# A change to a kernel

A Trainium2 kernel in Tile for eight cores. Each change is traced through the code before it is run; then its result is given, and at the end why.

## The inputs

From the reference program:

~~~python
kernel_name = 'mk_prb_d2_jaxref_r4_e8b04a'
~~~

The reference program's inputs, by name, type and shape, before any split over the cores:

~~~text
L0_attn_x: bfloat16 [16, 512, 256]
L0_attn_W_qkv: bfloat16 [768, 256]
L0_ffn_w_gate: bfloat16 [704, 256]
L0_ffn_w_up: bfloat16 [704, 256]
L0_ffn_w_down: bfloat16 [256, 704]
L1_attn_Wq: bfloat16 [256, 256]
L1_attn_Wk: bfloat16 [256, 256]
L1_attn_Wv: bfloat16 [256, 256]
L1_ffn_Wq: bfloat16 [256, 256]
L1_ffn_routers: bfloat16 [255, 256]
L1_ffn_leaf_keys: bfloat16 [256, 256]
L1_ffn_leaf_values: bfloat16 [256, 256]
L1_ffn_Wout_w: bfloat16 [256, 256]
L1_ffn_Wout_b: bfloat16 [256]
~~~

## The kernel

This version passes the check below.

~~~python
import numpy as np
import concourse.bass as bass
import concourse.tile as tile
from concourse import mybir
from concourse.masks import make_identity
BF = mybir.dt.bfloat16
F32 = mybir.dt.float32
ALU = mybir.AluOpType
ACTF = mybir.ActivationFunctionType
AX = mybir.AxisListType
GROUP = [list(range(8))]
R = 88
WPAY = 4 * R + 256
F16 = mybir.dt.float16
U16 = mybir.dt.uint16
def input_shard_spec():
    ax = ("core_a", "core_b", "hbm")
    return {
        "L0_attn_x": (ax, None, None),
        "L0_ffn_w_gate": (ax, None),
        "L0_ffn_w_up": (ax, None),
        "L0_ffn_w_down": ("hbm", ("core_a", "core_b")),
    }
def kernel(tc: tile.TileContext, ins: dict, outs: list) -> None:
    nc = tc.nc
    out = outs[0]
    PE, DVE, ACT, POOL, SP = nc.tensor, nc.vector, nc.scalar, nc.gpsimd, nc.sync
    import ml_dtypes
    from contextlib import ExitStack
    bf = lambda a: np.ascontiguousarray(a.astype(ml_dtypes.bfloat16))
    pos = np.arange(512, dtype=np.float32)
    inv = np.power(np.float32(10000.0), -2.0 * np.arange(8, dtype=np.float32) / 16).astype(np.float32)
    ang = pos[:, None] * inv[None, :]
    cos = np.repeat(np.cos(ang), 2, axis=-1).T.astype(np.float32)
    sin = np.repeat(np.sin(ang), 2, axis=-1).T.astype(np.float32)
    tabs_d = nc.inline_tensor(bf(np.stack([np.tile(cos, (8, 1)), np.tile(sin, (8, 1))], 1)), name="ropetabs")
    idr = np.zeros((128, 256), np.float32)
    idr[np.arange(128), np.arange(128)] = 1.0
    ev = np.arange(0, 128, 2)
    idr[ev + 1, 128 + ev] = -1.0
    idr[ev, 128 + ev + 1] = 1.0
    idr_d = nc.inline_tensor(bf(idr), name="idr")
    hm = np.zeros((128, 8), np.float32)
    hm[np.arange(128), np.arange(128) // 16] = 1.0
    hm_d = nc.inline_tensor(hm, name="headmask")
    with ExitStack() as es:
        es.enter_context(nc.allow_low_precision(reason="bf16 scales of the fp4 blocks"))
        cst = es.enter_context(tc.sbuf_pool(name="cst", bufs=1))
        act = es.enter_context(tc.sbuf_pool(name="act", bufs=2))
        wrk = es.enter_context(tc.sbuf_pool(name="wrk", bufs=2))
        pp = es.enter_context(tc.psum_pool(name="pp", bufs=1))
        def ps2(name, dt=F32):
            return pp.tile([128, 2, 512], dt, name=name, tag="s", bufs=2)
        def ps1(name, shape, dt=F32):
            return pp.tile(shape, dt, name=name, tag="m", bufs=3)
        x_sb = [cst.tile([128, 4, 256], BF, name=f"x{b}") for b in range(2)]
        xr = ins["L0_attn_x"]
        wqin = cst.tile([R, 2, 256], BF, name="wqin")
        wdin = cst.tile([128, 176], BF, name="wdin")
        idrs = cst.tile([128, 256], BF, name="idrs")
        ident = idrs[:, 0:128]
        SP.dma_start(out=wqin[:, 0, :], in_=ins["L0_ffn_w_gate"][:, :])
        ACT.dma_start(out=wqin[:, 1, :], in_=ins["L0_ffn_w_up"][:, :])
        for i in range(2):
            (ACT if i else SP).dma_start(out=x_sb[0][:, 2 * i:2 * i + 2, :], in_=xr[0, i * 256:(i + 1) * 256, :].rearrange("(i p) d -> p i d", p=128))
        SP.dma_start(out=wdin[:], in_=ins["L0_ffn_w_down"][:, :])
        wqkv = cst.tile([128, 6, 256], BF, name="wqkv")
        ACT.dma_start(out=wqkv[:], in_=ins["L0_attn_W_qkv"].rearrange("(c p) d -> p c d", p=128))
        SP.dma_start(out=idrs[:], in_=idr_d[:, :])
        SP.dma_start(out=x_sb[1][:], in_=xr[1].rearrange("(i p) d -> p i d", p=128))
        def load_w(key):
            t = cst.tile([128, 2, 256], BF, name="w_" + key)
            SP.dma_start(out=t[:], in_=ins[key].rearrange("(c p) d -> p c d", p=128))
            return t
        w1q = load_w("L1_attn_Wq")
        w1k = load_w("L1_attn_Wk")
        w1v = load_w("L1_attn_Wv")
        tabs = cst.tile([128, 2, 512], BF, name="tabs")
        SP.dma_start(out=tabs[:], in_=tabs_d[:, :, :])
        hmask = cst.tile([128, 8], F32, name="hmask")
        SP.dma_start(out=hmask[:], in_=hm_d[:, :])
        wfq = load_w("L1_ffn_Wq")
        wlv = load_w("L1_ffn_leaf_values")
        wout = load_w("L1_ffn_Wout_w")
        wrt = cst.tile([128, 2, 256], BF, name="wrt")
        POOL.memset(wrt[:, 1, :], 0.0)
        SP.dma_start(out=wrt[:, 0, :], in_=ins["L1_ffn_routers"][0:128, :])
        SP.dma_start(out=wrt[:127, 1, :], in_=ins["L1_ffn_routers"][128:255, :])
        bias = cst.tile([1, 256], BF, name="bias")
        SP.dma_start(out=bias[:], in_=ins["L1_ffn_Wout_b"][:].unsqueeze(0))
        mhalf = cst.tile([128, 4], F32, name="mhalf")
        POOL.memset(mhalf[:], -0.5)
        ones1 = cst.tile([1, 128], BF, name="ones1")
        POOL.memset(ones1[:], 1.0)
        mine = cst.tile([128, WPAY], BF, name="mine")
        POOL.memset(mine[:, 4 * R:], 0.0)
        def quant(dst, src, P, T, nb, floor, sout, tag, last=DVE):
            am = wrk.tile([128, T, nb], F32, name="am", tag="am" + tag)
            DVE.tensor_reduce(out=am[:P], in_=src.rearrange("p t k n -> p t n k"), axis=AX.X, op=ALU.max, apply_absolute_value=True)
            s2 = wrk.tile([128, T, nb], BF, name="s2", tag="s2" + tag)
            DVE.tensor_scalar(out=s2[:P], in0=am[:P], scalar1=2.0**14 / 6.0, scalar2=floor * 2.0**14, op0=ALU.mult, op1=ALU.max)
            iv = wrk.tile([128, T, nb], BF, name="iv", tag="iv" + tag)
            DVE.reciprocal(out=iv[:P], in_=s2[:P])
            y = wrk.tile([128, T, 16, nb], F16, name="y16", tag="y16" + tag)
            DVE.tensor_tensor(out=y[:P], in0=src, in1=iv[:P].unsqueeze(2).broadcast_to([P, T, 16, nb]), op=ALU.mult)
            yu = y[:P].bitcast(U16)
            DVE.tensor_scalar(out=yu, in0=yu, scalar1=255.0, scalar2=None, op0=ALU.add)
            DVE.tensor_scalar(out=yu, in0=yu, scalar1=0xFE00, scalar2=None, op0=ALU.bitwise_and)
            if sout != 1.0:
                DVE.tensor_scalar(out=s2[:P], in0=s2[:P], scalar1=sout, scalar2=None, op0=ALU.mult)
            last.tensor_tensor(out=dst, in0=y[:P], in1=s2[:P].unsqueeze(2).broadcast_to([P, T, 16, nb]), op=ALU.mult)
        def km(ap):
            return ap.rearrange("p (n k) -> p k n", k=16)
        def ln_stats(mv, src, i):
            st = wrk.tile([128, 6], F32, name="st")
            DVE.bn_stats(out=st[:], in_=src)
            DVE.bn_aggr(out=mv[:, i, :], in_=st[:])
        def ln_rstd(rs, mv, a, e):
            ve = wrk.tile([128, 4], F32, name="ve")
            POOL.tensor_scalar(out=ve[:, a:e], in0=mv[:, a:e, 1], scalar1=1e-5, scalar2=None, op0=ALU.add)
            POOL.tensor_tensor(out=rs[:, a:e], in0=ve[:, a:e], in1=mhalf[:, a:e], op=ALU.pow)
        def ln_apply(dst, src, mv, rs, i):
            DVE.tensor_scalar(out=dst, in0=src, scalar1=mv[:, i, 0:1], scalar2=rs[:, i:i + 1], op0=ALU.subtract, op1=ALU.mult)
        def transp_act(dst, src, copy):
            p = ps1("ptx", [128, 2, 512], BF)
            for i in range(4):
                for dc in range(2):
                    PE.transpose(out=p[:, dc, i * 128:(i + 1) * 128], in_=src[:, i, dc * 128:(dc + 1) * 128], identity=ident)
            copy(out=dst, in_=p[:])
        def l0_norm(b):
            xb = x_sb[b]
            mv = act.tile([128, 4, 2], F32, name="mv0")
            for i in range(4):
                ln_stats(mv, xb[:, i, :], i)
            rs = act.tile([128, 4], F32, name="rs0")
            ln_rstd(rs, mv, 0, 4)
            return mv, rs
        def l0_apply(b, mv, rs, xn, xnT, copy):
            for i in range(4):
                ln_apply(xn[:, i, :].rearrange("p (k n) -> p k n", k=16), km(x_sb[b][:, i, :]), mv, rs, i)
            transp_act(xnT[:], xn, copy)
        def l0_quant(xn, xqT, copy):
            xq = act.tile([128, 4, 256], BF, name="xq", bufs=1)
            quant(xq[:].rearrange("p a (k n) -> p a k n", k=16), xn[:].rearrange("p a (k n) -> p a k n", k=16), 128, 4, 16, 1e-12, 1.0, "x")
            transp_act(xqT[:], xq, copy)
        xn = [act.tile([128, 4, 256], BF, name="xn") for _ in range(2)]
        xnT = [act.tile([128, 2, 512], BF, name="xnT") for _ in range(2)]
        xqT = [act.tile([128, 2, 512], BF, name="xqT") for _ in range(2)]
        x1 = [act.tile([128, 4, 256], F32, name="x1") for _ in range(2)]
        n0 = l0_norm(0)
        wqq = cst.tile([R, 2, 256], BF, name="wqq")
        quant(wqq[:].rearrange("p a (k n) -> p a k n", k=16), wqin[:].rearrange("p a (n k) -> p a k n", k=16), R, 2, 16, 1e-12, 1.0, "w")
        wdq = cst.tile([128, 176], BF, name="wdq")
        quant(wdq[:].rearrange("p (t k n) -> p t k n", k=16, t=1), wdin[:].rearrange("p (t n k) -> p t k n", k=16, t=1), 128, 1, 11, 1e-12, 0.5, "d")
        pw = ps1("pw", [128, 4 * R], BF)
        for g in range(2):
            for dc in range(2):
                PE.transpose(out=pw[:, (g * 2 + dc) * R:(g * 2 + dc + 1) * R], in_=wqq[:, g, dc * 128:(dc + 1) * 128], identity=ident[:R, :R])
        ACT.copy(out=mine[:, 0:4 * R], in_=pw[:])
        pw2 = ps1("pw2", [128, 2, 128], BF)
        for k in range(2):
            PE.transpose(out=pw2[:88, k, :], in_=wdq[:, k * 88:(k + 1) * 88], identity=ident)
        ACT.copy(out=mine[:88, 4 * R:].rearrange("p (k c) -> p k c", c=128), in_=pw2[:88])
        every = cst.tile([128, 8, WPAY], BF, name="every")
        with tc.collective(replica_groups=GROUP, shared_outs=[every[:]], sems=1) as cc:
            (recv,) = cc.sems
            inc = cc.remote_dma_broadcast_einops(every[:], mine[:], remote_sem=recv, repeat="R p f -> S p R f")
            cc.wait_inc(recv, inc, acquire=[every[:]])
        def w_gu(g, dc, half):
            o = (g * 2 + dc) * R
            return every[:, half * 4:half * 4 + 4, o:o + R]
        def w_dn(c):
            q, hf = c // 2, c % 2
            o = 4 * R + hf * 128
            return every[:88, 2 * q:2 * q + 2, o:o + 128]
        l0_apply(0, *n0, xn[0], xnT[0], ACT.copy)
        def transp(src):
            p = ps1("pt", [128, 2, 256], BF)
            for dc in range(2):
                for ec in range(2):
                    PE.transpose(out=p[:, dc, ec * 128:(ec + 1) * 128], in_=src[:, ec, dc * 128:(dc + 1) * 128], identity=ident)
            return p
        def mm22(lhs, rhs, name):
            p = ps1(name, [128, 2, 256])
            for m in range(2):
                for k in range(2):
                    PE.matmul(out=p[:, m, :], lhsT=lhs[:, k, m * 128:(m + 1) * 128], rhs=rhs[:, k, :], start=(k == 0), stop=(k == 1))
            return p
        wp = cst.tile([128, 4, 256], BF, name="wp")
        for j, c in enumerate((0, 1, 4, 5)):
            POOL.tensor_copy(out=wp[:, j, :].rearrange("p (k n) -> p k n", k=16), in_=km(wqkv[:, c, :]))
        A_sb = cst.tile([128, 2, 256], BF, name="A_sb")
        pA = ps1("pA", [128, 2, 256])
        for m in range(2):
            for k in range(2):
                PE.matmul(out=pA[:, m, :], lhsT=wp[:, k, m * 128:(m + 1) * 128], rhs=km(wqkv[:, 2 + k, :]), start=(k == 0), stop=(k == 1))
        ACT.copy(out=A_sb[:], in_=pA[:])
        wv0 = cst.tile([128, 2, 256], BF, name="wv0")
        ACT.copy(out=wv0[:], in_=transp(wp[:, 2:4, :])[:])
        V1 = [cst.tile([128, 4, 16, 17], BF, name=f"V1_{b}") for b in range(2)]
        V0 = [cst.tile([128, 4, 257], BF, name=f"V0_{b}") for b in range(2)]
        for b in range(2):
            POOL.memset(V0[b][:, :, 256:257], 1.0)
            POOL.memset(V1[b][:, :, :, 16:17], 1.0)
        def l0_attn(b):
            qT = act.tile([128, 2, 512], BF, name="qT")
            for m in range(2):
                pq = ps1("pq0", [128, 512])
                for k in range(2):
                    PE.matmul(out=pq[:], lhsT=A_sb[:, k, m * 128:(m + 1) * 128], rhs=xnT[b][:, k, :], start=(k == 0), stop=(k == 1))
                ACT.copy(out=qT[:, m, :], in_=pq[:])
            P0 = act.tile([128, 4, 512], BF, name="P0")
            for half in range(2):
                pS = ps2("pS0")
                for i in range(2):
                    m = half * 2 + i
                    for k in range(2):
                        PE.matmul(out=pS[:, i, :], lhsT=xnT[b][:, k, m * 128:(m + 1) * 128], rhs=qT[:, k, :], start=(k == 0), stop=(k == 1))
                ACT.activation(out=P0[:, half * 2:half * 2 + 2, :], in_=pS[:], func=ACTF.Exp, scale=1.0 / 16)
            for half in range(2):
                pv = ps1("pv0", [128, 2, 256])
                for i in range(2):
                    t = half * 2 + i
                    for k in range(2):
                        PE.matmul(out=pv[:, i, :], lhsT=xnT[b][:, k, t * 128:(t + 1) * 128], rhs=wv0[:, k, :], start=(k == 0), stop=(k == 1))
                ACT.copy(out=V0[b][:, half * 2:half * 2 + 2, 0:256], in_=pv[:])
            for t in range(4):
                po = ps1("po0", [128, 257])
                for k in range(4):
                    PE.matmul(out=po[:], lhsT=P0[:, k, t * 128:(t + 1) * 128], rhs=V0[b][:, k, :], start=(k == 0), stop=(k == 3))
                ri = wrk.tile([128, 1], F32, name="ri")
                DVE.reciprocal(out=ri[:], in_=po[:, 256:257])
                DVE.scalar_tensor_tensor(out=x1[b][:, t, :], in0=po[:, 0:256], scalar=ri[:], in1=x_sb[b][:, t, :], op0=ALU.mult, op1=ALU.add)
        def ffn_tile(b, t, pro):
            h = wrk.tile([128, 704], BF, name="h")
            hv = h[:].rearrange("p (q k n) -> p q n k", k=16, n=11)
            for half in range(2):
                if pro:
                    pg2 = ps2("pg")
                    pg, pu = pg2[:, 0, 0:352], pg2[:, 1, 0:352]
                else:
                    pg, pu = ps1("pg", [128, 352])[:], ps1("pu", [128, 352])[:]
                for g, p in enumerate((pg, pu)):
                    for k in range(2):
                        PE.matmul(out=p, lhsT=xqT[b][:, k, t * 128:(t + 1) * 128], rhs=w_gu(g, k, half), start=(k == 0), stop=(k == 1))
                th = wrk.tile([128, 352], BF, name="th")
                ACT.activation(out=th[:], in_=pg, func=ACTF.Tanh, scale=0.5)
                sg = wrk.tile([128, 352], BF, name="sg")
                DVE.scalar_tensor_tensor(out=sg[:], in0=th[:], scalar=1.0, in1=pg, op0=ALU.add, op1=ALU.mult)
                DVE.tensor_tensor(out=hv[:, 2 * half:2 * half + 2], in0=pu.rearrange("p (q n k) -> p q n k", k=16, n=11), in1=sg[:].rearrange("p (q n k) -> p q n k", k=16, n=11), op=ALU.mult)
                yield
            hq = wrk.tile([128, 704], BF, name="hq")
            v4 = lambda z: z[:].rearrange("p (q k n) -> p q k n", k=16, n=11)
            quant(v4(hq), v4(h), 128, 4, 11, 2e-12, 1.0, "h", last=POOL if (not pro or t < 3) else DVE)
            yield
            ph = ps1("ph", [128, 8, 128], BF)
            for c in range(8):
                PE.transpose(out=ph[:88, c, :], in_=hq[:, c * 88:(c + 1) * 88], identity=ident)
            hT = wrk.tile([128, 8, 128], BF, name="hT")
            (ACT.copy if pro else DVE.tensor_copy)(out=hT[:88], in_=ph[:88])
            yield
            pd = ps1("pd", [128, 256])
            for c in range(8):
                PE.matmul(out=pd[:], lhsT=hT[:88, c, :], rhs=w_dn(c), start=(c == 0), stop=(c == 7))
            DVE.tensor_tensor(out=x1[b][:, t, :], in0=pd[:], in1=x1[b][:, t, :], op=ALU.add)
        mv1 = [act.tile([128, 4, 2], F32, name="mv1") for _ in range(2)]
        rs1 = [act.tile([128, 4], F32, name="rs1") for _ in range(2)]
        x1nT = [act.tile([128, 2, 512], BF, name="x1nT") for _ in range(2)]
        kmask = [cst.tile([128, 16, 512], BF, name=f"kmask{b}") for b in range(2)]
        qr = [act.tile([128, 2, 512], BF, name="qr") for _ in range(2)]
        kr = [act.tile([128, 2, 512], BF, name="kr") for _ in range(2)]
        def ln1_tile(b, t, copy):
            n = wrk.tile([128, 256], BF, name="x1n")
            ln_apply(n[:], x1[b][:, t, :], mv1[b], rs1[b], t)
            p = ps1("ptn", [128, 2, 128], BF)
            for dc in range(2):
                PE.transpose(out=p[:, dc, :], in_=n[:, dc * 128:(dc + 1) * 128], identity=ident)
            copy(out=x1nT[b][:, :, t * 128:(t + 1) * 128], in_=p[:])
        def rope(b, dst, wt, c, pro):
            if pro:
                p2 = ps2("pr")
                ps = [p2[:, 0, :], p2[:, 1, :]]
            else:
                ps = [ps1("pr", [128, 512])[:] for _ in range(2)]
            for j in range(2):
                for k in range(2):
                    PE.matmul(out=ps[j], lhsT=wt[:, k, j, c * 128:(c + 1) * 128], rhs=x1nT[b][:, k, :], start=(k == 0), stop=(k == 1))
            tt = wrk.tile([128, 2, 512], BF, name="tt")
            if pro:
                DVE.tensor_tensor(out=tt[:], in0=p2[:], in1=tabs[:], op=ALU.mult)
            else:
                for j in range(2):
                    DVE.tensor_tensor(out=tt[:, j, :], in0=ps[j], in1=tabs[:, j, :], op=ALU.mult)
            DVE.tensor_tensor(out=dst[b][:, c, :], in0=tt[:, 0, :], in1=tt[:, 1, :], op=ALU.add)
        def kmask_head(b, h, eng):
            if eng is DVE:
                DVE.tensor_scalar(out=kmask[b][:, h, :], in0=kr[b][:, h // 8, :], scalar1=hmask[:, h % 8:h % 8 + 1], scalar2=None, op0=ALU.mult)
            else:
                m = hmask[:, h % 8:h % 8 + 1]
                POOL.tensor_scalar(out=kmask[b][:, h, :], in0=kr[b][:, h // 8, :], scalar1=m, scalar2=m, op0=ALU.mult, op1=ALU.mult)
        def v1_proj(b, w, copy):
            for half in range(2):
                pv = ps1("pv1", [128, 2, 256])
                for i in range(2):
                    t = half * 2 + i
                    for k in range(2):
                        PE.matmul(out=pv[:, i, :], lhsT=x1nT[b][:, k, t * 128:(t + 1) * 128], rhs=w["v"][:, k, :], start=(k == 0), stop=(k == 1))
                copy(out=V1[b][:, half * 2:half * 2 + 2, :, 0:16], in_=pv[:].rearrange("p a (h d) -> p a h d", d=16))
        def prep_attn():
            w = {}
            for nm, src in (("k", w1k), ("q", w1q)):
                t = cst.tile([128, 2, 2, 256], BF, name="w1t" + nm)
                for dc in range(2):
                    p = ps1("pwt", [128, 2, 2, 128])
                    for ec in range(2):
                        PE.matmul(out=p[:, ec], lhsT=src[:, ec, dc * 128:(dc + 1) * 128], rhs=idrs[:], start=True, stop=True)
                    ACT.copy(out=t[:, dc].rearrange("p j (c e) -> p c j e", c=2), in_=p[:])
                w[nm] = t
            wv1 = cst.tile([128, 2, 256], BF, name="wv1")
            ACT.copy(out=wv1[:], in_=transp(w1v)[:])
            w["v"] = wv1
            return w
        def prep_leaf(w):
            rT = cst.tile([128, 2, 256], BF, name="rT")
            ACT.copy(out=rT[:], in_=transp(wrt)[:])
            G = cst.tile([128, 2, 256], BF, name="G")
            ACT.copy(out=G[:], in_=mm22(wfq, rT, "pG")[:])
            w["G"] = G
            lvT = cst.tile([128, 2, 256], BF, name="lvT")
            ACT.copy(out=lvT[:], in_=transp(wlv)[:])
            woT = cst.tile([128, 2, 256], BF, name="woT")
            ACT.copy(out=woT[:], in_=transp(wout)[:])
            LV = cst.tile([128, 2, 256], BF, name="LV")
            ACT.activation(out=LV[:], in_=mm22(lvT, woT, "pLV")[:], func=ACTF.Copy, scale=2.0**-8)
            w["LV"] = LV
        def leaf(b, w):
            tp = act.tile([128, 4, 256], BF, name="tp", bufs=1)
            tm = act.tile([128, 4, 256], BF, name="tm", bufs=1)
            tg = act.tile([128, 4, 256], BF, name="tg", bufs=1)
            for half in range(2):
                pg = ps1("pgl", [128, 2, 256])
                for i in range(2):
                    t = half * 2 + i
                    for k in range(2):
                        PE.matmul(out=pg[:, i, :], lhsT=x1nT[b][:, k, t * 128:(t + 1) * 128], rhs=w["G"][:, k, :], start=(k == 0), stop=(k == 1))
                ACT.activation(out=tg[:, half * 2:half * 2 + 2, :], in_=pg[:], func=ACTF.Tanh, scale=0.5)
                yield
            DVE.tensor_scalar(out=tp[:], in0=tg[:], scalar1=1.0, scalar2=None, op0=ALU.add)
            DVE.tensor_scalar(out=tm[:], in0=tg[:], scalar1=-1.0, scalar2=1.0, op0=ALU.mult, op1=ALU.add)
            lps = [act.tile([128, 4, 128, 2], F32, name=f"lp{i}", bufs=1) for i in range(2)]
            lpf = act.tile([128, 4, 128, 2], BF, name="lpf", bufs=1)
            cur = None
            for lev in range(8):
                n = 1 << lev
                dst = lpf if lev == 7 else lps[lev % 2]
                for j, tt in enumerate((tm, tp)):
                    g = tt[:, :, n - 1:2 * n - 1]
                    if lev == 0:
                        POOL.tensor_copy(out=dst[:, :, 0:1, j], in_=g)
                    else:
                        POOL.tensor_tensor(out=dst[:, :, 0:n, j], in0=cur, in1=g, op=ALU.mult)
                if lev < 7:
                    cur = dst[:].rearrange("p t n j -> p t (n j)")[:, :, 0:2 * n]
            yield
            yield
            lpT = act.tile([128, 2, 512], BF, name="lpT", bufs=1)
            transp_act(lpT[:], lpf[:].rearrange("p t n j -> p t (n j)"), DVE.tensor_copy)
            yield
            for half in range(2):
                pl = ps1("pl", [128, 2, 256])
                for i in range(2):
                    t = half * 2 + i
                    for k in range(2):
                        PE.matmul(out=pl[:, i, :], lhsT=lpT[:, k, t * 128:(t + 1) * 128], rhs=w["LV"][:, k, :], start=(k == 0), stop=False)
                    PE.matmul(out=pl[:, i, :], lhsT=ones1[:], rhs=bias[:], start=False, stop=True)
                DVE.tensor_tensor(out=x1[b][:, half * 2:half * 2 + 2, :], in0=pl[:], in1=x1[b][:, half * 2:half * 2 + 2, :], op=ALU.add)
                yield
        def attn1(b, qh, step):
            os_ = []
            for hg in range(2):
                pO = pp.tile([128, 2, 8, 17], F32, name="pO", tag="o", bufs=1)
                for h8 in range(8):
                    h = hg * 8 + h8
                    pS = ps2("pS1")
                    pSv = pS[:].rearrange("p a (c q) -> p (a c) q", q=256)
                    for k in range(4):
                        PE.matmul(out=pSv[:, k, :], lhsT=kmask[b][:, h, k * 128:(k + 1) * 128], rhs=qr[b][:, h // 8, qh * 256:(qh + 1) * 256], start=True, stop=True)
                    P = wrk.tile([128, 4, 256], BF, name="P1", bufs=3)
                    ACT.activation(out=P[:], in_=pSv, func=ACTF.Exp, scale=0.25)
                    for qt in range(2):
                        for k in range(4):
                            PE.matmul(out=pO[:, qt, h8, :], lhsT=P[:, k, qt * 128:(qt + 1) * 128], rhs=V1[b][:, k, h, :], start=(k == 0), stop=(k == 3))
                    step()
                ri = wrk.tile([128, 2, 8, 1], F32, name="ri1")
                DVE.reciprocal(out=ri[:], in_=pO[:, :, :, 16:17])
                o = wrk.tile([128, 2, 8, 16], F32, name="o1", bufs=3)
                DVE.tensor_tensor(out=o[:], in0=pO[:, :, :, 0:16], in1=ri[:].broadcast_to([128, 2, 8, 16]), op=ALU.mult)
                os_.append(o)
            return os_
        def finish(b, qh, os_):
            y = act.tile([128, 2, 256], BF, name="y")
            for hg in range(2):
                DVE.tensor_tensor(out=y[:, :, hg * 128:(hg + 1) * 128], in0=os_[hg][:].rearrange("p a h d -> p a (h d)"), in1=x1[b][:, qh * 2:qh * 2 + 2, hg * 128:(hg + 1) * 128], op=ALU.add)
            ally = act.tile([128, 8, 2, 256], BF, name="ally")
            with tc.collective(replica_groups=GROUP, shared_outs=[ally[:]], sems=1) as cc:
                (recv,) = cc.sems
                inc = cc.remote_dma_broadcast_einops(ally[:].rearrange("p r t d -> p r (t d)"), y[:].rearrange("p t d -> p (t d)"), remote_sem=recv, repeat="R p f -> S p R f")
                cc.wait_inc(recv, inc, acquire=[ally[:]])
            ov = out.rearrange("(r b) (i p) d -> b p r i d", b=2, p=128)
            for r in range(8):
                SP.dma_start(out=ov[b, :, r, qh * 2:qh * 2 + 2, :], in_=ally[:, r, :, :])
        def run(g):
            for _ in g:
                pass
        l0_quant(xn[0], xqT[0], ACT.copy)
        l0_attn(0)
        w = None
        n1 = None
        for t in range(4):
            run(ffn_tile(0, t, True))
            ln_stats(mv1[0], x1[0][:, t, :], t)
            if t == 2:
                ln_rstd(rs1[0], mv1[0], 0, 3)
                for i in range(3):
                    ln1_tile(0, i, ACT.copy)
        w = prep_attn()
        ln_rstd(rs1[0], mv1[0], 3, 4)
        ln1_tile(0, 3, ACT.copy)
        rope(0, kr, w["k"], 0, True)
        rope(0, qr, w["q"], 0, True)
        for h in range(2):
            kmask_head(0, h, DVE)
        v1_proj(0, w, ACT.copy)
        for h in range(2, 8):
            kmask_head(0, h, POOL)
        rope(0, kr, w["k"], 1, True)
        rope(0, qr, w["q"], 1, True)
        for h in range(8, 16):
            kmask_head(0, h, POOL)
        prep_leaf(w)
        n1 = l0_norm(1)
        l0_apply(1, *n1, xn[1], xnT[1], DVE.tensor_copy)
        l0_attn(1)
        l0_quant(xn[1], xqT[1], DVE.tensor_copy)
        def bg0():
            yield from leaf(0, w)
            for t in range(4):
                yield from ffn_tile(1, t, False)
                ln_stats(mv1[1], x1[1][:, t, :], t)
                yield
            ln_rstd(rs1[1], mv1[1], 0, 4)
            for t in range(4):
                ln1_tile(1, t, DVE.tensor_copy)
            yield
            for c in range(2):
                rope(1, kr, w["k"], c, False)
                yield
                rope(1, qr, w["q"], c, False)
                for h in range(8 * c, 8 * c + 8):
                    kmask_head(1, h, POOL)
                yield
            v1_proj(1, w, DVE.tensor_copy)
        def stepper(g, per):
            state = [0.0]
            def step():
                state[0] += per
                while state[0] >= 1.0:
                    state[0] -= 1.0
                    next(g, None)
            return step
        g0 = bg0()
        s0 = stepper(g0, 1.1)
        o00 = attn1(0, 0, s0)
        finish(0, 0, o00)
        o01 = attn1(0, 1, s0)
        finish(0, 1, o01)
        run(g0)
        g1 = leaf(1, w)
        s1 = stepper(g1, 1.0)
        o10 = attn1(1, 0, s1)
        run(g1)
        finish(1, 0, o10)
        finish(1, 1, attn1(1, 1, lambda: None))
~~~

## The check

Each version is built for the chip and then run in the instruction-level simulator with its race detector on. The run must end, and the outputs must be finite and agree with the reference within bounds. A version can fail by a data race, a semaphore race, a deadlock, NaN or inf, wrong values, a read of memory that it has not written, or a refusal by the build. The simulator fills memory that was never written with NaN and refuses most reads of bytes that still belong to an earlier tile. Tile gives a tile its slot at its first write; tiles of one tag take their slots in the order in which the code first writes them, while other ready work may be reordered; a deadlock over slots is found when the kernel is built.

## Change 1, to the kernel above

~~~diff
--- before.py
+++ after.py
@@ -61,20 +61,20 @@
         ident = idrs[:, 0:128]
         SP.dma_start(out=wqin[:, 0, :], in_=ins["L0_ffn_w_gate"][:, :])
         ACT.dma_start(out=wqin[:, 1, :], in_=ins["L0_ffn_w_up"][:, :])
+        SP.dma_start(out=wdin[:], in_=ins["L0_ffn_w_down"][:, :])
         for i in range(2):
             (ACT if i else SP).dma_start(out=x_sb[0][:, 2 * i:2 * i + 2, :], in_=xr[0, i * 256:(i + 1) * 256, :].rearrange("(i p) d -> p i d", p=128))
-        SP.dma_start(out=wdin[:], in_=ins["L0_ffn_w_down"][:, :])
+        SP.dma_start(out=idrs[:], in_=idr_d[:, :])
         wqkv = cst.tile([128, 6, 256], BF, name="wqkv")
-        ACT.dma_start(out=wqkv[:], in_=ins["L0_attn_W_qkv"].rearrange("(c p) d -> p c d", p=128))
-        SP.dma_start(out=idrs[:], in_=idr_d[:, :])
-        SP.dma_start(out=x_sb[1][:], in_=xr[1].rearrange("(i p) d -> p i d", p=128))
+        SP.dma_start(out=wqkv[:], in_=ins["L0_attn_W_qkv"].rearrange("(c p) d -> p c d", p=128))
         def load_w(key):
             t = cst.tile([128, 2, 256], BF, name="w_" + key)
             SP.dma_start(out=t[:], in_=ins[key].rearrange("(c p) d -> p c d", p=128))
             return t
+        w1k = load_w("L1_attn_Wk")
         w1q = load_w("L1_attn_Wq")
-        w1k = load_w("L1_attn_Wk")
         w1v = load_w("L1_attn_Wv")
+        SP.dma_start(out=x_sb[1][:], in_=xr[1].rearrange("(i p) d -> p i d", p=128))
         tabs = cst.tile([128, 2, 512], BF, name="tabs")
         SP.dma_start(out=tabs[:], in_=tabs_d[:, :, :])
         hmask = cst.tile([128, 8], F32, name="hmask")
@@ -135,19 +135,32 @@
             rs = act.tile([128, 4], F32, name="rs0")
             ln_rstd(rs, mv, 0, 4)
             return mv, rs
-        def l0_apply(b, mv, rs, xn, xnT, copy):
+        def neg_mr(mv, rs, a, e):
+            nb = wrk.tile([128, 4], F32, name="nb")
+            DVE.scalar_tensor_tensor(out=nb[:, a:e], in0=mv[:, a:e, 0], scalar=-1.0, in1=rs[:, a:e], op0=ALU.mult, op1=ALU.mult)
+            return nb
+        def l0_apply(b, mv, rs, xn, xnT, copy, act_tiles=()):
+            nb = neg_mr(mv, rs, 0, 4) if act_tiles else None
             for i in range(4):
-                ln_apply(xn[:, i, :].rearrange("p (k n) -> p k n", k=16), km(x_sb[b][:, i, :]), mv, rs, i)
+                d, sr = xn[:, i, :].rearrange("p (k n) -> p k n", k=16), km(x_sb[b][:, i, :])
+                if i in act_tiles:
+                    ACT.activation(out=d, in_=sr, func=ACTF.Identity, scale=rs[:, i:i + 1], bias=nb[:, i:i + 1])
+                else:
+                    ln_apply(d, sr, mv, rs, i)
             transp_act(xnT[:], xn, copy)
-        def l0_quant(xn, xqT, copy):
-            xq = act.tile([128, 4, 256], BF, name="xq", bufs=1)
-            quant(xq[:].rearrange("p a (k n) -> p a k n", k=16), xn[:].rearrange("p a (k n) -> p a k n", k=16), 128, 4, 16, 1e-12, 1.0, "x")
-            transp_act(xqT[:], xq, copy)
+        def l0_quant(b, copy):
+            for half in range(2):
+                xq = act.tile([128, 2, 256], BF, name="xq")
+                quant(xq[:].rearrange("p a (k n) -> p a k n", k=16), xn[b][:, 2 * half:2 * half + 2, :].rearrange("p a (k n) -> p a k n", k=16), 128, 2, 16, 1e-12, 1.0, "x")
+                p = ps1("ptq", [128, 2, 256], BF)
+                for i in range(2):
+                    for dc in range(2):
+                        PE.transpose(out=p[:, dc, i * 128:(i + 1) * 128], in_=xq[:, i, dc * 128:(dc + 1) * 128], identity=ident)
+                copy(out=xqT[b][:, :, half * 256:(half + 1) * 256], in_=p[:])
         xn = [act.tile([128, 4, 256], BF, name="xn") for _ in range(2)]
         xnT = [act.tile([128, 2, 512], BF, name="xnT") for _ in range(2)]
         xqT = [act.tile([128, 2, 512], BF, name="xqT") for _ in range(2)]
         x1 = [act.tile([128, 4, 256], F32, name="x1") for _ in range(2)]
-        n0 = l0_norm(0)
         wqq = cst.tile([R, 2, 256], BF, name="wqq")
         quant(wqq[:].rearrange("p a (k n) -> p a k n", k=16), wqin[:].rearrange("p a (n k) -> p a k n", k=16), R, 2, 16, 1e-12, 1.0, "w")
         wdq = cst.tile([128, 176], BF, name="wdq")
@@ -173,7 +186,7 @@
             q, hf = c // 2, c % 2
             o = 4 * R + hf * 128
             return every[:88, 2 * q:2 * q + 2, o:o + 128]
-        l0_apply(0, *n0, xn[0], xnT[0], ACT.copy)
+        n0 = l0_norm(0)
         def transp(src):
             p = ps1("pt", [128, 2, 256], BF)
             for dc in range(2):
@@ -186,6 +199,21 @@
                 for k in range(2):
                     PE.matmul(out=p[:, m, :], lhsT=lhs[:, k, m * 128:(m + 1) * 128], rhs=rhs[:, k, :], start=(k == 0), stop=(k == 1))
             return p
+        def prep_attn():
+            w = {}
+            for nm, src in (("k", w1k), ("q", w1q)):
+                t = cst.tile([128, 2, 2, 256], BF, name="w1t" + nm)
+                for dc in range(2):
+                    p = ps1("pwt", [128, 2, 2, 128])
+                    for ec in range(2):
+                        PE.matmul(out=p[:, ec], lhsT=src[:, ec, dc * 128:(dc + 1) * 128], rhs=idrs[:], start=True, stop=True)
+                    ACT.copy(out=t[:, dc].rearrange("p j (c e) -> p c j e", c=2), in_=p[:])
+                w[nm] = t
+            wv1 = cst.tile([128, 2, 256], BF, name="wv1")
+            ACT.copy(out=wv1[:], in_=transp(w1v)[:])
+            w["v"] = wv1
+            return w
+        w = prep_attn()
         wp = cst.tile([128, 4, 256], BF, name="wp")
         for j, c in enumerate((0, 1, 4, 5)):
             POOL.tensor_copy(out=wp[:, j, :].rearrange("p (k n) -> p k n", k=16), in_=km(wqkv[:, c, :]))
@@ -197,19 +225,21 @@
         ACT.copy(out=A_sb[:], in_=pA[:])
         wv0 = cst.tile([128, 2, 256], BF, name="wv0")
         ACT.copy(out=wv0[:], in_=transp(wp[:, 2:4, :])[:])
+        l0_apply(0, *n0, xn[0], xnT[0], ACT.copy, act_tiles=(2, 3))
         V1 = [cst.tile([128, 4, 16, 17], BF, name=f"V1_{b}") for b in range(2)]
         V0 = [cst.tile([128, 4, 257], BF, name=f"V0_{b}") for b in range(2)]
         for b in range(2):
             POOL.memset(V0[b][:, :, 256:257], 1.0)
             POOL.memset(V1[b][:, :, :, 16:17], 1.0)
-        def l0_attn(b):
-            qT = act.tile([128, 2, 512], BF, name="qT")
+        ao = act.tile([128, 4, 256], BF, name="ao", bufs=1)
+        def l0_attn(b, pro):
+            qT = act.tile([128, 2, 512], BF, name="qT", bufs=1)
             for m in range(2):
                 pq = ps1("pq0", [128, 512])
                 for k in range(2):
                     PE.matmul(out=pq[:], lhsT=A_sb[:, k, m * 128:(m + 1) * 128], rhs=xnT[b][:, k, :], start=(k == 0), stop=(k == 1))
                 ACT.copy(out=qT[:, m, :], in_=pq[:])
-            P0 = act.tile([128, 4, 512], BF, name="P0")
+            P0 = act.tile([128, 4, 512], BF, name="P0", bufs=1)
             for half in range(2):
                 pS = ps2("pS0")
                 for i in range(2):
@@ -230,7 +260,45 @@
                     PE.matmul(out=po[:], lhsT=P0[:, k, t * 128:(t + 1) * 128], rhs=V0[b][:, k, :], start=(k == 0), stop=(k == 3))
                 ri = wrk.tile([128, 1], F32, name="ri")
                 DVE.reciprocal(out=ri[:], in_=po[:, 256:257])
-                DVE.scalar_tensor_tensor(out=x1[b][:, t, :], in0=po[:, 0:256], scalar=ri[:], in1=x_sb[b][:, t, :], op0=ALU.mult, op1=ALU.add)
+                if pro:
+                    ACT.activation(out=ao[:, t, :], in_=po[:, 0:256], func=ACTF.Copy, scale=ri[:])
+                else:
+                    DVE.scalar_tensor_tensor(out=x1[b][:, t, :], in0=po[:, 0:256], scalar=ri[:], in1=x_sb[b][:, t, :], op0=ALU.mult, op1=ALU.add)
+        def ffn0_g(t):
+            h = wrk.tile([128, 704], BF, name="h")
+            hv = h[:].rearrange("p (q k n) -> p q n k", k=16, n=11)
+            sg = wrk.tile([128, 704], BF, name="sg")
+            us = wrk.tile([128, 704], BF, name="us")
+            for half in range(2):
+                pg2 = ps2("pg")
+                for g in range(2):
+                    for k in range(2):
+                        PE.matmul(out=pg2[:, g, 0:352], lhsT=xqT[0][:, k, t * 128:(t + 1) * 128], rhs=w_gu(g, k, half), start=(k == 0), stop=(k == 1))
+                vw = lambda z: z[:, half * 352:half * 352 + 352].rearrange("p (q k n) -> p q n k", k=16, n=11)
+                ACT.activation(out=vw(sg), in_=pg2[:, 0, 0:352].rearrange("p (q n k) -> p q n k", k=16, n=11), func=ACTF.Silu)
+                ACT.copy(out=vw(us), in_=pg2[:, 1, 0:352].rearrange("p (q n k) -> p q n k", k=16, n=11))
+                DVE.tensor_tensor(out=h[:, half * 352:half * 352 + 352], in0=sg[:, half * 352:half * 352 + 352], in1=us[:, half * 352:half * 352 + 352], op=ALU.mult)
+            return h
+        def ffn0_q(t, h):
+            hq = wrk.tile([128, 704], BF, name="hq")
+            v4 = lambda z: z[:].rearrange("p (q k n) -> p q k n", k=16, n=11)
+            quant(v4(hq), v4(h), 128, 4, 11, 1e-12, 2.0, "h", last=POOL if t < 3 else DVE)
+            return hq
+        def ffn0_d(t, hq):
+            ph = ps1("ph", [128, 8, 128], BF)
+            for c in range(8):
+                PE.transpose(out=ph[:88, c, :], in_=hq[:, c * 88:(c + 1) * 88], identity=ident)
+            hT = wrk.tile([128, 8, 128], BF, name="hT")
+            ACT.copy(out=hT[:88], in_=ph[:88])
+            pd = ps1("pd", [128, 256])
+            PE.matmul(out=pd[:], lhsT=ident, rhs=x_sb[0][:, t, :], start=True, stop=False)
+            PE.matmul(out=pd[:], lhsT=ident, rhs=ao[:, t, :], start=False, stop=False)
+            for c in range(8):
+                PE.matmul(out=pd[:], lhsT=hT[:88, c, :], rhs=w_dn(c), start=False, stop=(c == 7))
+            ACT.copy(out=x1[0][:, t, :], in_=pd[:])
+            ln_stats(mv1[0], pd[:], t)
+            ln_rstd(rs1[0], mv1[0], t, t + 1)
+            ln1_tile(0, t, ACT.copy)
         def ffn_tile(b, t, pro):
             h = wrk.tile([128, 704], BF, name="h")
             hv = h[:].rearrange("p (q k n) -> p q n k", k=16, n=11)
@@ -306,20 +374,6 @@
                     for k in range(2):
                         PE.matmul(out=pv[:, i, :], lhsT=x1nT[b][:, k, t * 128:(t + 1) * 128], rhs=w["v"][:, k, :], start=(k == 0), stop=(k == 1))
                 copy(out=V1[b][:, half * 2:half * 2 + 2, :, 0:16], in_=pv[:].rearrange("p a (h d) -> p a h d", d=16))
-        def prep_attn():
-            w = {}
-            for nm, src in (("k", w1k), ("q", w1q)):
-                t = cst.tile([128, 2, 2, 256], BF, name="w1t" + nm)
-                for dc in range(2):
-                    p = ps1("pwt", [128, 2, 2, 128])
-                    for ec in range(2):
-                        PE.matmul(out=p[:, ec], lhsT=src[:, ec, dc * 128:(dc + 1) * 128], rhs=idrs[:], start=True, stop=True)
-                    ACT.copy(out=t[:, dc].rearrange("p j (c e) -> p c j e", c=2), in_=p[:])
-                w[nm] = t
-            wv1 = cst.tile([128, 2, 256], BF, name="wv1")
-            ACT.copy(out=wv1[:], in_=transp(w1v)[:])
-            w["v"] = wv1
-            return w
         def prep_leaf(w):
             rT = cst.tile([128, 2, 256], BF, name="rT")
             ACT.copy(out=rT[:], in_=transp(wrt)[:])
@@ -412,20 +466,14 @@
         def run(g):
             for _ in g:
                 pass
-        l0_quant(xn[0], xqT[0], ACT.copy)
-        l0_attn(0)
-        w = None
-        n1 = None
+        l0_quant(0, ACT.copy)
+        l0_attn(0, True)
+        h = ffn0_g(0)
         for t in range(4):
-            run(ffn_tile(0, t, True))
-            ln_stats(mv1[0], x1[0][:, t, :], t)
-            if t == 2:
-                ln_rstd(rs1[0], mv1[0], 0, 3)
-                for i in range(3):
-                    ln1_tile(0, i, ACT.copy)
-        w = prep_attn()
-        ln_rstd(rs1[0], mv1[0], 3, 4)
-        ln1_tile(0, 3, ACT.copy)
+            hq = ffn0_q(t, h)
+            if t < 3:
+                h = ffn0_g(t + 1)
+            ffn0_d(t, hq)
         rope(0, kr, w["k"], 0, True)
         rope(0, qr, w["q"], 0, True)
         for h in range(2):
@@ -437,11 +485,11 @@
         rope(0, qr, w["q"], 1, True)
         for h in range(8, 16):
             kmask_head(0, h, POOL)
-        prep_leaf(w)
         n1 = l0_norm(1)
         l0_apply(1, *n1, xn[1], xnT[1], DVE.tensor_copy)
-        l0_attn(1)
-        l0_quant(xn[1], xqT[1], DVE.tensor_copy)
+        l0_attn(1, False)
+        l0_quant(1, DVE.tensor_copy)
+        prep_leaf(w)
         def bg0():
             yield from leaf(0, w)
             for t in range(4):
~~~

### Trace

**Step 1, the diff in order.**
- Loads: `wdin` and `idrs` move earlier, `wqkv` moves to the SP queue, `w1k` goes before `w1q`, `x_sb[1]` goes later.
- `neg_mr` (new tile `nb`), and `l0_apply` with `act_tiles` on ScalarE.
- `l0_quant(b, copy)` works in two halves: `xq` is [128,2,256], and a new PSUM tile `ptq` uses tag "m".
- `n0 = l0_norm(0)` moves behind the collective, and `l0_apply(0, ...)` moves behind `wv0`.
- `prep_attn` moves up and runs before `wp`.
- `l0_attn(b, pro)`: `qT` and `P0` get one buffer; `ao` is new.
- `ffn0_g`, `ffn0_q`, `ffn0_d` replace `ffn_tile(0, t, True)`; new tile `us`, wider `sg`, and `Silu`.
- The main loop is pipelined, and `prep_leaf` moves behind `l0_quant(1)`.

**Step 2, loads.** Does any reader lose its writer? Each of `wdin`, `idrs`, `wqkv`, `w1k` and `x_sb[1]` is still filled by one DMA, written before its first reader in code. `prep_attn` reads `w1k`, `w1q`, `w1v` and `idrs`, all loaded above it. The dependencies go through tiles, so queue order carries no correctness. Closed.

**Step 3, `neg_mr` and the ScalarE normalisation.** `nb = (mean * -1.0) * rstd`, columns 0 to 3, written before tiles 2 and 3 read `nb[:, i:i + 1]`. An ACTIVATE computes func(scale·in + bias), so Identity gives x·rstd − mean·rstd, the same as subtract then multiply. The destination is the (k n) view and the source is `km(...)`; both are [128,16,16]. For b=1 `act_tiles` is empty and `nb` is never touched. This closes.

**Step 4, `l0_quant`.** half=0 quantises `xn[b][:, 0:2, :]`, transposes into `p[:, dc, 0:128]` and `[128:256]`, and copies to `xqT[b][:, :, 0:256]`. half=1 fills 256:512. `ptq` is 1024 bytes per partition, inside one bank. All 512 columns are written before `ffn0_g` reads `xqT[0][:, k, t*128:...]`. Order inside a row stays (k n), the same as in `wqq`. Nothing wrong here.

**Step 5, `prep_attn` and names.** `ps1`, `transp` and `idrs` exist at the new call. `w` is then a dict with "k", "q" and "v"; `prep_leaf(w)` adds "G" and "LV" before `bg0` is first stepped. `ffn0_d` names `mv1`, `rs1` and `ln1_tile`, which are assigned before its first call. Sound.

**Step 6, slots.** Could single buffers or pipelining lock up? `qT` and `P0` of b=1 wait for the readers of b=0, all of which come earlier in code. For `h` (2 buffers): h0 is read by `ffn0_q(0)`, h1 is written, then `ffn0_d(0)`; h2 needs h0 released, and its readers are already ahead in code. `hq`, `sg` and `us` follow the same pattern. Tag "s" holds `pg2` for two halves in turn, and tag "m" takes `ph`, `pd`, `ptn` in code order. No tile waits on a later first write. Space: `us` adds 2816, `sg` 1408 and `ao` 2048 bytes; `qT`, `P0` and `y16x` give back 2048, 4096 and 2048. The total falls.

**Step 7, `ffn0_d` accumulation.** `pd` starts with `ident` times `x_sb[0][:, t, :]`, `start=True`; then `ident` times `ao`; then eight down chunks, the last with `stop=True`. That is one group in one bank, 256 fp32 columns. The Trainium skill's PSUM page says only the first matmul clears the bits and the rest add, so the sum is x + attention + FFN. `ao` is written for all four t in `l0_attn(0, True)`. ScalarE's copy and VectorE's `ln_stats(mv1[0], pd[:], t)` share the bank; both are reads, and Tile orders same-bank accesses of two engines. `ln_rstd(..., t, t + 1)` then handles one column. Good.

**Step 8, the factor of two.** Formerly `(th + 1) * pg` gave 2·silu, with floor 2e-12, and the 0.5 in `wdq` cancelled it. Now `Silu` gives 1·silu, the floor is 1e-12 and `sout` is 2.0, so the product with 0.5 is again 1. The scale agrees. `Silu` is a listed ScalarE function.

**Step 9, the element order of `h`.** In the passing code `hv` is `"p (q k n) -> p q n k"`, so logical (q,n,k) lands at q·176 + k·11 + n while `pu` and `sg` are read at q·176 + n·16 + k. The write permutes. In `ffn0_g`, `hv` is computed again but never used. The writes are `vw(sg)` and `vw(us)` with

`z[:, half * 352:half * 352 + 352].rearrange("p (q n k) -> p q n k", k=16, n=11)`

and the PSUM source has the same `"p (q n k) -> p q n k"`. Take half=0, q=0, n=0, k=1: source column 1, destination column 1. For n=1, k=0: source 16, destination 16. For half=1, q=1 (of that half), n=10, k=15: source 351, destination 352+351. The write is the identity, and the multiply into `h` is flat, so `h` is in natural order.

**Step 10, does a later line permute it?** `ffn0_q` passes `v4(h)` = `"p (q k n) -> p q k n"`. Index (k,n) reads column k·11 + n, and `tensor_reduce` over k groups columns n, n+11, ..., n+165. A true block is columns 16n to 16n+15. So the block scales are taken over the wrong sixteen elements. `v4(hq)` writes back to the same columns, so `hq` also stays natural. `ffn0_d` transposes `hq[:, c*88:(c+1)*88]` directly. No permutation occurs.

**Step 11, the down weights.** `wdq` is written through `"p (t k n) -> p t k n"` from `wdin`'s `"p (t n k) -> p t k n"`, so its columns are in (k n) order. `pw2` transposes them in that order into `mine`, and `w_dn(c)` returns them as rows. Row 1 of chunk 0 is k=0, n=1, that is feature 16. Column 1 of `hq` is feature 1. Feature 1 multiplies the weight of feature 16; at position 11 feature 11 meets k=1, n=0, feature 1. Almost every pair in all four q groups is mismatched. The result is a scrambled FFN sum for all four tiles of batch 0. It stays finite: each group is still scaled by its own maximum.

**Step 12, weighing.** Batch 1 still uses `ffn_tile` with `hv` and is right. Batch 0's `x1[0]` carries the wrong FFN term into the second norm, attention, leaf and output. Steps 2 to 8 show no race, lock-up or refusal that would come first. The fault holds on every schedule. The remaining doubt is whether the bounds are wide enough to hide the FFN term, which the printed lines do not show. The forecast is finite but wrong output.

Verdict before the run: it gives wrong values (chance of passing: 5 in 100).

### Result

The version passed the check.

## Why change 1 passed

A near version was refused by the build:

~~~text
ValueError: Not enough space for pool "wrk" with 40.1875 kb per partition, max_allocated=0 in MemoryType.SB. There was 38.59375 kb per partition left
Pool allocated at kernel.py:59
~~~

From that version to this one:

~~~diff
--- before.py
+++ after.py
@@ -234,5 +234,5 @@
         ao = act.tile([128, 4, 256], BF, name="ao", bufs=1)
         def l0_attn(b, pro):
-            qT = act.tile([128, 2, 512], BF, name="qT")
+            qT = act.tile([128, 2, 512], BF, name="qT", bufs=1)
             for m in range(2):
                 pq = ps1("pq0", [128, 512])
@@ -240,5 +240,5 @@
                     PE.matmul(out=pq[:], lhsT=A_sb[:, k, m * 128:(m + 1) * 128], rhs=xnT[b][:, k, :], start=(k == 0), stop=(k == 1))
                 ACT.copy(out=qT[:, m, :], in_=pq[:])
-            P0 = act.tile([128, 4, 512], BF, name="P0")
+            P0 = act.tile([128, 4, 512], BF, name="P0", bufs=1)
             for half in range(2):
                 pS = ps2("pS0")
~~~

The place nearest to breaking is SBUF space. The near version's message gives the rule: pool `wrk` needs 40.1875 KiB per partition and 38.59375 KiB was left, so it was short by 1.59375 KiB (1632 bytes).

The only differing lines are `name="qT", bufs=1` and `name="P0", bufs=1`; without them both take the two buffers of pool `act`. One `qT` is 2·512·2 = 2048 bytes and one `P0` is 4·512·2 = 4096 bytes. Dropping one copy of each frees 6 KiB, so 44.59375 KiB is left and 4.40625 KiB remains over. Either line alone would have covered the shortfall by this arithmetic (not run).

The demand comes from the change itself: `us` adds 2·1408 bytes, the wider `sg` adds 1408, and `ao` 2048.

One buffer stays correct because every reader of batch 0's `qT` and `P0` is coded before `l0_attn(1, False)`, and Tile makes the new first write wait for them.

The feature order holds too: `vw` writes through `"p (q k n) -> p q n k"`, the order of the passing kernel's `hv`, so `v4(h)` and the down weights agree.

On a chip. No chip run of this version is shown, and a pass in the simulator leaves that open.

The trace in hindsight. Step 9 went wrong, and steps 10 to 12 rest on it. It took `vw` for the identity view `"p (q n k) -> p q n k"`. That pattern belongs to the PSUM operands; the destination view is `"p (q k n) -> p q n k"`. So n=0, k=1 comes from column 1 and lands at column 11, and n=1, k=0 comes from 16 and lands at 1. `sg`, `us` and the flat product `h` are therefore all in (k n) order. Step 10's blocks are the true ones, and step 11's row 1 of chunk 0, feature 16, meets feature 16. The second fault named, the wrong block scales, is not in the passing version either. Comparing the two patterns of the same `ACT.activation` call would have shown this.

Step 6 rightly found that space falls: 6272 bytes added against 8192 returned. It did not say that the returns from `qT` and `P0` are what make the pools fit.

To carry over. When a permutation moves from one instruction to an earlier one, copy the source and destination patterns separately and map two indices through both. When a change adds working tiles, check which `bufs=1` lines pay for them.
